# A change to a kernel

A Trainium2 kernel in Tile. Each change is traced through the code before it is run; then its result is given, and at the end why.

## The reference

~~~python
import numpy as np
import jax
import jax.numpy as jnp
def _softmax(x, axis=-1):
    return jax.nn.softmax(x, axis=axis)
def _gelu(x):
    return jax.nn.gelu(x, approximate=True)
def _silu(x):
    return jax.nn.silu(x)
def _sigmoid(x):
    return jax.nn.sigmoid(x)
def _layernorm(x, axis=-1, eps=1e-05):
    m = jnp.mean(x, axis=axis, keepdims=True)
    v = jnp.var(x, axis=axis, keepdims=True)
    return (x - m) / jnp.sqrt(v + eps)
def _scatter_add(tgt, idx, src, axis=0):
    return tgt.at[idx].add(src)
def _segment_sum(src, seg, n):
    return jax.ops.segment_sum(src, seg, n)
kernel_name = 'mk_seq_postln_d1_jaxref_r8_41ce86'
def setup_inputs(seed: int=0):
    np.random.seed(seed)
    _w = jnp.asarray
    def _L0_attn_setup():
        import jax, jax.numpy as jnp
        import numpy as np
        HEADS = 16
        DIM_HEAD = 64
        B, T, C = (4, 256, 128)
        def apply_rope(x):
            d = x.shape[-1]
            seq_len = x.shape[1]
            inv_freq = 1.0 / 10000.0 ** (jnp.arange(0, d, 2, dtype=jnp.float32) / d)
            pos = jnp.arange(seq_len, dtype=jnp.float32)
            ang = pos[:, None] * inv_freq[None, :]
            sin = jnp.sin(ang)[None]
            cos = jnp.cos(ang)[None]
            x1, x2 = (x[..., 0::2], x[..., 1::2])
            rot = jnp.stack([x1 * cos - x2 * sin, x1 * sin + x2 * cos], axis=-1)
            return rot.reshape(x.shape)
        key = jax.random.key(seed)
        ks = jax.random.split(key, 6)
        inner = HEADS * DIM_HEAD
        w = 0.02
        return {'x': jax.random.normal(ks[0], (B, T, C), dtype=jnp.float32), 'Wq': jax.random.normal(ks[1], (C, inner), dtype=jnp.float32) * w, 'Wk': jax.random.normal(ks[2], (C, inner), dtype=jnp.float32) * w, 'Wv': jax.random.normal(ks[3], (C, inner), dtype=jnp.float32) * w, 'Wo': jax.random.normal(ks[4], (inner, C), dtype=jnp.float32) * w, 'bo': jnp.zeros((C,), dtype=jnp.float32)}
    _L0_attn_in = _L0_attn_setup()
    def _L0_ffn_setup():
        import jax, jax.numpy as jnp
        import numpy as np
        B, S, H, E, K, I = (4, 256, 128, 8, 2, 512)
        GATE_EPS = 1e-06
        LN_EPS = 1e-05
        key = jax.random.key(seed)
        k0, k1, k2, k3 = jax.random.split(key, 4)
        x = jax.random.normal(k0, (B, S, H), jnp.float32)
        gate_w = jax.random.normal(k1, (E, H), jnp.float32) * np.float32(np.sqrt(2.0 / (H + E)))
        expert_bias = jnp.zeros((E,), jnp.float32)
        w_up = jax.random.normal(k2, (E, I, H), jnp.float32) * np.float32(np.sqrt(2.0 / (H + I)))
        w_down = jax.random.normal(k3, (E, H, I), jnp.float32) * np.float32(np.sqrt(2.0 / (H + I)))
        return {'x': x, 'gate_w': gate_w, 'expert_bias': expert_bias, 'w_up': w_up, 'w_down': w_down}
    _L0_ffn_in = _L0_ffn_setup()
    _d = {'L0_attn_x': _L0_attn_in['x'], 'L0_attn_Wq': _L0_attn_in['Wq'], 'L0_attn_Wk': _L0_attn_in['Wk'], 'L0_attn_Wv': _L0_attn_in['Wv'], 'L0_attn_Wo': _L0_attn_in['Wo'], 'L0_attn_bo': _L0_attn_in['bo'], 'L0_ffn_gate_w': _L0_ffn_in['gate_w'], 'L0_ffn_expert_bias': _L0_ffn_in['expert_bias'], 'L0_ffn_w_up': _L0_ffn_in['w_up'], 'L0_ffn_w_down': _L0_ffn_in['w_down']}
    _x0 = _d['L0_attn_x']
    _d['L0_attn_x'] = jax.random.normal(jax.random.fold_in(jax.random.key(seed), 1), (8, 512, 128), dtype=_x0.dtype)
    del _x0
    return _d
def reference(L0_attn_x, L0_attn_Wq, L0_attn_Wk, L0_attn_Wv, L0_attn_Wo, L0_attn_bo, L0_ffn_gate_w, L0_ffn_expert_bias, L0_ffn_w_up, L0_ffn_w_down):
    def _L0_attn_ref(x, Wq, Wk, Wv, Wo, bo):
        import jax, jax.numpy as jnp
        import numpy as np
        HEADS = 16
        DIM_HEAD = 64
        B, T, C = (4, 256, 128)
        def apply_rope(x):
            d = x.shape[-1]
            seq_len = x.shape[1]
            inv_freq = 1.0 / 10000.0 ** (jnp.arange(0, d, 2, dtype=jnp.float32) / d)
            pos = jnp.arange(seq_len, dtype=jnp.float32)
            ang = pos[:, None] * inv_freq[None, :]
            sin = jnp.sin(ang)[None]
            cos = jnp.cos(ang)[None]
            x1, x2 = (x[..., 0::2], x[..., 1::2])
            rot = jnp.stack([x1 * cos - x2 * sin, x1 * sin + x2 * cos], axis=-1)
            return rot.reshape(x.shape)
        b, t, c = x.shape
        h, d = (HEADS, DIM_HEAD)
        scale = d ** (-0.5)
        def split_heads(z):
            return z.reshape(b, t, h, d).transpose(0, 2, 1, 3).reshape(b * h, t, d)
        q = split_heads(x @ Wq)
        k = split_heads(x @ Wk)
        v = split_heads(x @ Wv)
        q = apply_rope(q)
        k = apply_rope(k)
        sim = jnp.einsum('bid,bjd->bij', q, k) * scale
        causal = jnp.tril(jnp.ones((t, t), dtype=bool))
        sim = jnp.where(causal[None], sim, -jnp.inf)
        attn = jax.nn.softmax(sim, axis=-1)
        out = jnp.einsum('bij,bjd->bid', attn, v)
        out = out.reshape(b, h, t, d).transpose(0, 2, 1, 3).reshape(b, t, h * d)
        return out @ Wo + bo
    def _L0_ffn_ref(x, gate_w, expert_bias, w_up, w_down):
        import jax, jax.numpy as jnp
        import numpy as np
        B, S, H, E, K, I = (4, 256, 128, 8, 2, 512)
        GATE_EPS = 1e-06
        LN_EPS = 1e-05
        logits = jnp.einsum('bsh,eh->bse', x, gate_w) + expert_bias
        weights = jax.nn.softmax(logits, axis=-1)
        top_w, top_i = jax.lax.top_k(weights, K)
        top_w = top_w / (jnp.sum(top_w, axis=-1, keepdims=True) + GATE_EPS)
        sparse_w = jnp.sum(jax.nn.one_hot(top_i, E, dtype=weights.dtype) * top_w[..., None], axis=-2)
        out = jnp.zeros_like(x)
        for e in range(E):
            h = jax.nn.gelu(jnp.einsum('bsh,ih->bsi', x, w_up[e]), approximate=False)
            y = jnp.einsum('bsi,hi->bsh', h, w_down[e])
            out = out + sparse_w[..., e:e + 1] * y
        mu = jnp.mean(out, axis=-1, keepdims=True)
        var = jnp.mean(jnp.square(out - mu), axis=-1, keepdims=True)
        out = (out - mu) * jax.lax.rsqrt(var + LN_EPS)
        return out + x
    x = L0_attn_x
    x = _layernorm(x + _L0_attn_ref(x, L0_attn_Wq, L0_attn_Wk, L0_attn_Wv, L0_attn_Wo, L0_attn_bo), axis=-1)
    x = _layernorm(x + _L0_ffn_ref(x, L0_ffn_gate_w, L0_ffn_expert_bias, L0_ffn_w_up, L0_ffn_w_down), axis=-1)
    return x
_drawn_inputs = setup_inputs
def setup_inputs(seed=0):
    import zlib
    import numpy as np
    out = dict(_drawn_inputs(seed))
    spreads = {'L0_attn_bo': (0.0, 0.1), 'L0_ffn_expert_bias': (0.0, 0.1)}
    factors = {'L0_attn_Wq': 8.0, 'L0_attn_Wk': 8.0}
    for name, (base, spread) in spreads.items():
        noise = np.random.default_rng([zlib.crc32(name.encode()), seed]).standard_normal(out[name].shape)
        drawn = base * np.exp(spread * noise) if base else spread * noise
        out[name] = jnp.asarray(drawn.astype(out[name].dtype))
    for name, factor in factors.items():
        out[name] = (out[name] * factor).astype(out[name].dtype)
    return out
~~~

## The kernel

This version passes the check below. Parts that the changes do not touch are left out, as marked.

~~~python
from contextlib import ExitStack
import numpy as np
import concourse.bass as bass
import concourse.tile as tile
from concourse import mybir
from concourse._compat import with_exitstack
from concourse.bass import IndirectOffsetOnAxis
from concourse.masks import make_identity
F32 = mybir.dt.float32
F16 = mybir.dt.float16
BF16 = mybir.dt.bfloat16
I32 = mybir.dt.int32
U32 = mybir.dt.uint32
AF = mybir.ActivationFunctionType
ALU = mybir.AluOpType
AX = mybir.AxisListType
P = 128
B, T, C = 8, 512, 128
NT = T // P
HEADS, HD = 16, 64
INNER = HEADS * HD
NPAIR = HEADS // 2
E, I, K = 8, 512, 2
NI = I // P
TOK = B * T
SX = 16.0
SW = 1024.0
SQ = 8.0
SO = 64.0
MS = 16.0
EXPC = 64.0
BIG = 256.0
VW = HD + 2
QA, QB, KA, KB = range(4)
# ... lines 35 to 42 stand in the diff
    return ap.unsqueeze(axis).to_broadcast(shape)
@with_exitstack
def moe_transformer_kernel(ctx: ExitStack, tc: tile.TileContext, x, xT, wq, wk, wv, wo, bo, gwT, ebias, wuT, wdT, ropec, ropes, out, dbg=None):
    nc = tc.nc
    PS = bass.MemoryType.PSUM
    cpool = ctx.enter_context(tc.tile_pool(name="cpool", bufs=1))
    dpool = ctx.enter_context(tc.tile_pool(name="dpool", bufs=1, space=bass.MemoryType.DRAM))
    ident = cpool.tile([P, P], F32, tag="ident", name="ident")
    make_identity(nc, ident)
    cosT = cpool.tile([P, T], F32, tag="cosT", name="cosT")
    sinT = cpool.tile([P, T], F32, tag="sinT", name="sinT")
    nc.sync.dma_start(cosT, ropec)
    nc.sync.dma_start(sinT, ropes)
    cmask = cpool.tile([P, T], F32, tag="cmask", name="cmask")
    nc.gpsimd.memset(cmask, 0.0)
    nc.gpsimd.affine_select(
        cmask[:, T - P :], cmask[:, T - P :], pattern=[[-1, P]], compare_op=ALU.is_ge, fill=-1.0e30, base=0, channel_multiplier=1
    )
    triu = cpool.tile([P, P], BF16, tag="triu", name="triu")
    nc.gpsimd.memset(triu, 1.0)
    nc.gpsimd.affine_select(triu, triu, pattern=[[1, P]], compare_op=ALU.is_gt, fill=0.0, base=0, channel_multiplier=-1)
    ones16 = cpool.tile([P, P], BF16, tag="ones16", name="ones16")
    nc.gpsimd.memset(ones16, 1.0)
    iota8 = cpool.tile([P, E], F32, tag="iota8", name="iota8")
    nc.gpsimd.iota(iota8, pattern=[[1, E]], base=0, channel_multiplier=0, allow_small_or_imprecise_dtypes=True)
    toki = cpool.tile([P, B * NT], F32, tag="toki", name="toki")
    nc.gpsimd.iota(toki, pattern=[[P * K, B * NT]], base=0, channel_multiplier=K, allow_small_or_imprecise_dtypes=True)
    gw = cpool.tile([P, E], F32, tag="gw", name="gw")
# ... lines 71 to 86 stand in the diff
    nc.vector.tensor_scalar_mul(identb, ident, BIG)
    dmask = cpool.tile([P, P], F16, tag="dmask", name="dmask")
    nc.gpsimd.memset(dmask, 0.0)
    nc.gpsimd.affine_select(dmask, dmask, pattern=[[1, P]], compare_op=ALU.is_ge, fill=-60000.0, base=0, channel_multiplier=-1)
    mhalf = cpool.tile([P, 4 * NT], F32, tag="mhalf", name="mhalf")
    nc.gpsimd.memset(mhalf, -0.5)
    X1 = dpool.tile([TOK, C], F32, tag="X1", name="X1")
    bo_b = cpool.tile([P, C], F32, tag="bo_b", name="bo_b")
    nc.sync.dma_start(bo_b, bo.unsqueeze(0).to_broadcast([P, C]))
    wqkv_h = cpool.tile([P, 3, INNER], F16, tag="wqkv_h", name="wqkv_h")
    wqkv_l = cpool.tile([P, 3, INNER], F16, tag="wqkv_l", name="wqkv_l")
    wo32 = cpool.tile([P, NPAIR, C], F32, tag="wo32", name="wo32")
    nc.sync.dma_start(wo32, wo.rearrange("(p r) c -> r p c", r=P))
    SYNC = mybir.DependencyInfo(mybir.DependencyClass.Sync, mybir.DependencyReason.DATA)
    groups = {"d": [], "z": []}
    def scatter(key, dst, idx, src):
        i = nc.gpsimd.indirect_dma_start(
            out=dst[:, :], out_offset=IndirectOffsetOnAxis(ap=idx.bitcast(U32), axis=0), in_=src, in_offset=None,
        ).ins
        tc.declare_no_dep(i, group=key, reason="the rows of any two scatters differ")
        tc.add_to_no_dep_group(key, i)
        groups[key].append(i)
    def after_scatters(key, i):
        for w in groups[key]:
            tc.add_manual_dep(i.ins, w.name, SYNC, reason="reads rows that any scatter wrote")
    attn = ctx.enter_context(ExitStack())
    stage = attn.enter_context(tc.tile_pool(name="stage", bufs=2))
    p2 = attn.enter_context(tc.tile_pool(name="p2", bufs=2))
    psp = attn.enter_context(tc.tile_pool(name="psp", bufs=2, space=PS))
    def split(dst_h, dst_l, src, scale):
        nc.scalar.activation(dst_h, src, AF.Copy, scale=scale)
        nc.vector.scalar_tensor_tensor(dst_l, src, scale, dst_h, ALU.mult, ALU.subtract)
    for i, w in enumerate((wq, wk, wv)):
        for hf in range(2):
            cs = slice(hf * T, hf * T + T)
            st = stage.tile([P, T], F32, tag="st", name="st")
            nc.sync.dma_start(st, w[:, cs])
            split(wqkv_h[:, i, cs], wqkv_l[:, i, cs], st, SW)
    NS, NV = 6, 5
    ST, VH, VL = [], [], []
    for i in range(NS):
        S = cpool.tile([P, 2, 4, T], F16, tag=f"S{i}", name=f"S{i}")
        ST.append(S)
        nc.gpsimd.memset(S[HD:P, :, QB], EXPC)
        nc.gpsimd.memset(S[HD:P, :, KB], 0.0)
        nc.gpsimd.memset(S[HD : HD + 2, :, KB], EXPC)
        nc.gpsimd.memset(S[HD : HD + 1, :, KB], -MS)
    for i in range(NV):
        VH.append(cpool.tile([P, NT, 2, VW], F16, tag=f"VH{i}", name=f"VH{i}"))
        VL.append(cpool.tile([P, NT, 2, HD], F16, tag=f"VL{i}", name=f"VL{i}"))
        nc.gpsimd.memset(VH[i][:, :, :, HD:], 1.0)
    xs = {}
    def load_x(b):
        st = stage.tile([P, T], F32, tag="st", name="st")
        nc.sync.dma_start(st, xT[:, b * T : b * T + T])
        xh = p2.tile([P, T], F16, tag="xh", name=f"xh{b}")
        xl = p2.tile([P, T], F16, tag="xl", name=f"xl{b}")
        split(xh, xl, st, SX)
        xs[b] = (xh, xl)
        yield
    XR = {}
    def load_xr(b):
        xr = p2.tile([P, NT, C], F32, tag="xr", name=f"xr{b}")
        nc.sync.dma_start(xr, x[b].rearrange("(t p) c -> p t c", p=P))
        yield
        nc.gpsimd.tensor_tensor(xr, xr, bc(bo_b, 1, NT), ALU.add)
        XR[b] = xr
    TT = {}
    KLO = nc.gpsimd
    def stage_proj(p):
        b, pr = divmod(p, NPAIR)
        xh, xl = xs[b]
        cs = slice(pr * P, pr * P + P)
        if p % 2 == 0:
            TT[p // 2] = (
                p2.tile([P, 4, T], F32, tag="t1", name=f"t1{p}"),
                p2.tile([P, 4, T], F32, tag="t2", name=f"t2{p}"),
            )
        t1, t2 = TT[p // 2]
        for t in range(2):
# ... lines 167 to 171 left out
            nc.vector.tensor_tensor(t1[:, i], ps, cosT, ALU.mult)
            nc.vector.tensor_tensor(t2[:, i], ps, sinT, ALU.mult)
            yield
            yield
        if p % 2 == 1:
            for r in range(2):
                nc.gpsimd.dma_start(t1[r:P:2], t2[1 - r : P : 2], accum_op=ALU.add)
        yield
    def stage_x(p):
        t1 = TT[p // 2][0][:, 2 * (p % 2) : 2 * (p % 2) + 2]
        yield
        yield
        yield
        X = p2.tile([P, 4, T], F16, tag="X", name=f"X{p}")
        nc.scalar.copy(X[:, 1:3], t1)
        yield
        nc.vector.tensor_tensor(X[:, 0], t1[:, 0], X[:, 1], ALU.subtract)
        KLO.tensor_tensor(X[:, 3], t1[:, 1], X[:, 2], ALU.subtract)
        yield
        yield
        S = ST[p % NS]
        for h in range(2):
            hs = slice(h * HD, h * HD + HD)
            nc.sync.dma_start(S[0:HD, h], X[hs])
            nc.sync.dma_start(S[HD:P, h, 0:4:2], X[hs, 1:3])
        yield
    def stage_v(p):
        b, pr = divmod(p, NPAIR)
        xh, xl = xs[b]
        cs = slice(pr * P, pr * P + P)
        ps = psp.tile([P, NT, P], F32, tag="proj", name="ps")
        for t in range(NT):
            ts = slice(t * P, t * P + P)
# ... lines 205 to 210 left out
        nc.scalar.activation(vh, vv, AF.Copy, scale=SO / (SX * SW))
        nc.vector.scalar_tensor_tensor(vl, vv, SO / (SX * SW), vh, ALU.mult, ALU.subtract)
        yield
    def stage_max(p):
        S = ST[p % NS]
        M = p2.tile([P, 2, NT], F32, tag="M", name=f"M{p}")
        i = 0
        for qt in (3, 2, 1, 0):
            for a in range(2):
# ... lines 220 to 222 left out
                scr = p2.tile([P, T], BF16, tag="scr", name="scr")
                nc.vector.tensor_tensor_reduce(
                    out=scr[:, :n], in0=ps[:, :n], in1=cmask[:, T - n :], scale=1.0, scalar=-1.0e30,
                    op0=ALU.add, op1=ALU.max, accum_out=M[:, a, qt : qt + 1],
                )
                i += 1
                if i in (1, 3, 5):
                    yield
        yield
        M16 = p2.tile([P, 2 * NT], F16, tag="M16", name=f"M16{p}")
        nc.vector.tensor_scalar_mul(M16, M.rearrange("p a t -> p (a t)"), 1.0 / MS)
        yield
        pt = psp.tile([2 * NT, P], F16, tag="smax", name="smaxT")
        nc.tensor.transpose(pt, M16, ident16)
        MT = p2.tile([2 * NT, P], F16, tag="MT", name=f"MT{p}")
        nc.scalar.copy(MT, pt)
        yield
        for a in range(2):
            nc.sync.dma_start(S[HD : HD + 1, a, QB, :], MT[a * NT : a * NT + NT])
        yield
    BANKS = [[(0, 0, 0)], [(1, 0, 0)], [(0, 1, 0), (0, 3, 384)], [(1, 1, 0), (1, 3, 384)], [(0, 2, 0), (1, 2, 256)]]
    LOC = {(a, kt): (bk, off) for bk, regs in enumerate(BANKS) for a, kt, off in regs}
    PB = {}
    def stage_scores(p):
        S = ST[p % NS]
        Ph = p2.tile([P, 5, T], F16, tag="Ph", name=f"Ph{p}")
        Pl = p2.tile([P, 5, T], F16, tag="Pl", name=f"Pl{p}")
        PB[p] = (Ph, Pl)
        for bk, regs in enumerate(BANKS):
            ps = psp.tile([P, T], F32, tag="st", name="st")
            for a, kt, off in regs:
                n = T - kt * P
                ks = slice(kt * P, kt * P + P)
                nc.tensor.matmul(ps[:, off : off + n], S[:, a, KA, ks], S[:, a, QA, kt * P :], start=True, stop=False)
                nc.tensor.matmul(ps[:, off : off + n], S[:, a, KB, ks], S[:, a, QB, kt * P :], start=False, stop=False)
                nc.tensor.matmul(ps[:, off : off + P], identb, dmask, start=False, stop=True)
            P32 = p2.tile([P, T], F32, tag="P32", name="P32", bufs=4)
            nc.scalar.activation(P32, ps, AF.Exp, scale=0.125 / (SQ * SQ))
            nc.scalar.activation(Ph[:, bk], ps, AF.Exp, scale=0.125 / (SQ * SQ))
            eng = nc.vector if bk in DVE_BANKS else nc.gpsimd
            eng.tensor_tensor(Pl[:, bk], P32, Ph[:, bk], ALU.subtract)
            yield
    OB = {}
    def stage_av(p):
        Ph, Pl = PB.pop(p)
        vh, vl = VH[p % NV], VL[p % NV]
        o = p2.tile([P, NT, 2 * HD], F32, tag="o", name=f"o{p}")
        OB[p] = o
        yield
        for qp in range(2):
            po = psp.tile([P, 2, 2, VW], F32, tag="po", name="po", bufs=1)
            for i in range(2):
                qt = 2 * qp + i
                for a in range(2):
                    for kt in range(qt + 1):
                        bk, off = LOC[a, kt]
                        c0 = off + (qt - kt) * P
                        ph = Ph[:, bk, c0 : c0 + P]
                        pl = Pl[:, bk, c0 : c0 + P]
                        nc.tensor.matmul(po[:, i, a], ph, vh[:, kt, a], start=(kt == 0), stop=False)
                        nc.tensor.matmul(po[:, i, a, 0:HD], ph, vl[:, kt, a], start=False, stop=False)
                        nc.tensor.matmul(po[:, i, a], pl, vh[:, kt, a], start=False, stop=(kt == qt))
                if qp == 1 and i == 0:
                    yield
            rec = p2.tile([P, 4, 1], F32, tag="rec", name="rec")
            pv = po.rearrange("p i a d -> p (i a) d")
            nc.vector.reciprocal(rec, pv[:, :, HD : HD + 1])
            ov = o[:, 2 * qp : 2 * qp + 2].rearrange("p i (a d) -> p (i a) d", d=HD)
            for i in range(4):
                nc.scalar.activation(ov[:, i], pv[:, i, 0:HD], AF.Copy, scale=rec[:, i])
            yield
        yield
    PY = {}
    def stage_wo(p):
        b, pr = divmod(p, NPAIR)
        o = OB.pop(p)
        yield
        pt = psp.tile([P, T], F32, tag="proj", name="pt")
        for t in range(NT):
            nc.tensor.transpose(pt[:, t * P : t * P + P], o[:, t], ident)
        ot = p2.tile([P, T], F32, tag="oT", name=f"oT{p}")
        nc.scalar.copy(ot, pt)
        yield
        yield
        yield
        if pr == 0:
            PY[b] = psp.tile([P, NT, C], F32, tag="py", name=f"py{b}", bufs=1)
        py = PY[b]
        for t in range(NT):
# ... lines 312 to 331 stand in the diff
        py = PY.pop(b)
        y = XR.pop(b)
        nc.vector.scalar_tensor_tensor(y, py, 1.0 / SO, y, ALU.mult, ALU.add)
        yield
        xb = p2.tile([P, NT, C], F32, tag="xb", name=f"xb{b}")
        layer_norm(xb, y, "a")
        nc.sync.dma_start(X1[b * T : b * T + T, :].rearrange("(t p) c -> p t c", p=P), xb)
        if dbg is not None:
            nc.sync.dma_start(dbg[b].rearrange("(t p) c -> p t c", p=P), xb)
        yield
        yield from stage_route(b, xb)
    def expert_weights(e):
        st = stage.tile([P, 2, I], F32, tag="ew", name="ew", bufs=1)
        nc.sync.dma_start(st[:, 0], wuT[:, e * I : e * I + I])
        nc.sync.dma_start(st[:, 1], wdT[:, e].rearrange("p b c -> p (b c)"))
        w16 = stage.tile([P, 2, 2, I], F16, tag="w16", name="w16", bufs=1)
        for i in range(2):
            split(w16[:, i, 0], w16[:, i, 1], st[:, i], SW)
            yield
        nc.sync.dma_start(W16[e], w16.rearrange("p a b c -> p (a b c)"))
    def stage_route(b, xb):
        D = p2.tile([P, NT, DW], F16, tag="D", name=f"D{b}")
        nc.vector.tensor_scalar_mul(D[:, :, 0:C], xb, SX)
        nc.vector.scalar_tensor_tensor(D[:, :, C : 2 * C], xb, SX, D[:, :, 0:C], ALU.mult, ALU.subtract)
        pt = psp.tile([P, NT, P], F32, tag="proj", name="pt")
        for t in range(NT):
            nc.tensor.transpose(pt[:, t], xb[:, t], ident)
        xt = p2.tile([P, NT, P], F32, tag="o", name="xt")
        nc.scalar.copy(xt, pt)
        yield
        pl = psp.tile([P, NT, E], F32, tag="proj", name="pl")
        for t in range(NT):
            nc.tensor.matmul(pl[:, t], xt[:, t], gw, start=True, stop=True)
        L = p2.tile([P, NT, E], F32, tag="L", name="L")
        nc.vector.tensor_tensor(L, pl, bc(eb_b, 1, NT), ALU.add)
        yield
        m8 = p2.tile([P, NT, 8], F32, tag="m8", name="m8")
        i8 = p2.tile([P, NT, 8], U32, tag="i8", name="i8")
        for t in range(NT):
            nc.vector.max(m8[:, t], L[:, t])
            nc.vector.max_index(i8[:, t], m8[:, t], L[:, t])
        ex = p2.tile([P, NT, E], F32, tag="ex", name="ex")
        nc.vector.tensor_tensor(ex, m8, m8[:, :, 0:1].to_broadcast([P, NT, E]), ALU.subtract)
        nc.scalar.activation(ex, ex, AF.Exp)
        yield
        z = p2.tile([P, NT], F32, tag="z", name="z")
        nc.vector.tensor_reduce(z, ex, AX.X, ALU.add)
        den = p2.tile([P, NT], F32, tag="den", name="den")
# ... lines 380 to 391 stand in the diff
        Cc = p2.tile([P, NT, E], BF16, tag="Cc", name="Cc")
        nc.vector.tensor_tensor(Cc, O[:, :, 0], O[:, :, 1], ALU.add)
        yield
        pk = psp.tile([P, NT + 1, E], F32, tag="proj", name="pk")
        for t in range(NT + 1):
            for t2 in range(t):
                nc.tensor.matmul(pk[:, t], ones16, Cc[:, t2], start=(t2 == 0), stop=(t == NT and t2 == NT - 1))
            if t < NT:
                nc.tensor.matmul(pk[:, t], triu, Cc[:, t], start=(t == 0), stop=True)
        rk = p2.tile([P, NT, E], F32, tag="rk", name="rk")
        nc.vector.tensor_tensor(rk, pk[:, 0:NT], bc(base, 1, NT), ALU.add)
        nc.vector.scalar_tensor_tensor(rk, bc(iota8, 1, NT), float(CAP), rk, ALU.mult, ALU.add)
        nc.vector.tensor_tensor(base, pk[:, NT], base, ALU.add)
        nc.vector.tensor_tensor(O, O, bc(rk, 2, K), ALU.mult)
        sl = p2.tile([P, NT, K], F32, tag="sl", name="sl")
        nc.vector.tensor_reduce(sl, O, AX.X, ALU.add)
        si = p2.tile([P, NT, K], I32, tag="si", name="si")
        nc.vector.tensor_copy(si, sl)
        for t in range(NT):
            for k in range(K):
                scatter("d", Dbuf, si[:, t, k : k + 1], D[:, t, :])
                yield
    NP = B * NPAIR
    todo = []
    live = []
    for _ in load_x(0):
        pass
    ORDER = (stage_scores, stage_av, stage_max, stage_x, stage_proj, stage_wo, stage_v)
    LAG = {stage_proj: -7, stage_x: -5, stage_max: -2, stage_v: -1, stage_scores: 0, stage_av: 1, stage_wo: 2}
    if True:
        for s in range(-7, NP + 3):
            q = s + 7
            if q % NPAIR == 6 and q // NPAIR + 1 < B:
                todo.insert(0, load_x(q // NPAIR + 1))
            if s >= 0 and s % NPAIR == 4 and s // NPAIR < B:
                todo.insert(0, load_xr(s // NPAIR))
            if q >= 0 and q % 5 == 3 and q // 5 < E:
                todo.append(expert_weights(q // 5))
            if s - 3 >= 0 and (s - 3) % NPAIR == NPAIR - 1:
                todo.append(stage_post((s - 3) // NPAIR))
            for fn in ORDER:
                p = s - LAG[fn]
                if 0 <= p < NP:
                    live.append((ORDER.index(fn), fn(p)))
            live.sort(key=lambda t: t[0])
            for _ in range(5):
                live = [t for t in live if next(t[1], "end") != "end"]
                if todo and next(todo[0], "end") == "end":
                    todo.pop(0)
        for g in todo + [expert_weights(e) for e in range((NP + 11) // 5, E)]:
            for _ in g:
                pass
# ... lines 444 to 460 stand in the diff
    V.tensor_reduce(tl, big, AX.X, ALU.add)
    V.tensor_copy(ci[:, 0:1], tl[:, 0:1])
    for e in range(1, E):
        V.tensor_tensor(ci[:, e : e + 1], ci[:, e - 1 : e], tl[:, e : e + 1], ALU.add)
    V.tensor_tensor(ce, ci, tl, ALU.subtract)
    lastt = tt("lastt", (1,))
    V.tensor_scalar_add(lastt, ci[:, E - 1 : E], -1.0)
    jj, over = tt("jj"), tt("over")
    V.tensor_scalar(jj, jt, lastt, None, ALU.min)
    V.tensor_scalar(over, jt, lastt, 1.0e6, ALU.is_gt, ALU.mult)
    G = tt("G", (NTILE, E))
    ex_, nj, cj = tt("ex_"), tt("nj"), tt("cj")
    V.tensor_tensor(G, bc(jj, 2, E), bc(ci, 1, NTILE), ALU.is_ge)
    V.tensor_reduce(ex_, G, AX.X, ALU.add)
    V.tensor_tensor(G, bc(ex_, 2, E), bc(iota8, 1, NTILE), ALU.is_equal)
    G2 = tt("G2", (NTILE, E))
    V.tensor_tensor(G2, G, bc(base, 1, NTILE), ALU.mult)
# ... lines 478 to 554 stand in the diff
    s = np.float32(SQ / (SX * SW))
    cos = np.repeat(np.cos(ang).T, 2, axis=0) * s
    sin = np.repeat(np.sin(ang).T, 2, axis=0) * s
    sin[1::2] *= -1
    cos = np.concatenate([cos, cos], axis=0).astype(np.float32)
    sin = np.concatenate([sin, sin], axis=0).astype(np.float32)
    return cos, sin
_OUTS = [((B, T, C), 'float32')]
def layout(inputs):
    a = {k: np.asarray(v) for k, v in inputs.items()}
    cos, sin = rope_tables()
    x = a['L0_attn_x']
    return {
        'x': x,
        'xT': x.reshape(TOK, C).T,
        'wq': a['L0_attn_Wq'],
        'wk': a['L0_attn_Wk'],
        'wv': a['L0_attn_Wv'],
        'wo': a['L0_attn_Wo'],
        'bo': a['L0_attn_bo'],
        'gwT': a['L0_ffn_gate_w'].T,
        'ebias': a['L0_ffn_expert_bias'],
        'wuT': a['L0_ffn_w_up'].transpose(2, 0, 1).reshape(C, E * I),
        'wdT': a['L0_ffn_w_down'].transpose(0, 2, 1).reshape(E, NI, P, C).transpose(2, 0, 1, 3),
        'ropec': cos,
        'ropes': sin,
    }
def kernel(**inputs):
    import concourse.bacc as _bacc
    import concourse.tile as _tile
    from concourse import mybir as _mybir
    from concourse.bass_utils import run_bass_kernel_spmd as _run
    nc = _bacc.Bacc("TRN2", target_bir_lowering=False, num_devices=1)
    arrays, args = {}, []
    for name, a in layout(inputs).items():
        a = np.ascontiguousarray(a)
        arrays[f"in_{name}_dram"] = a
        args.append(nc.dram_tensor(f"in_{name}_dram", a.shape, _mybir.dt.from_np(a.dtype), kind="ExternalInput").ap())
    for i, (shape, dtype) in enumerate(_OUTS):
        dt = _mybir.dt.from_np(np.dtype(dtype))
        args.append(nc.dram_tensor(f"out_{i}_dram", shape, dt, kind="ExternalOutput").ap())
    with _tile.TileContext(nc) as tc:
        moe_transformer_kernel(tc, *args)
    r = _run(nc, [arrays], core_ids=[0])
    got = tuple(r.results[0][f"out_{i}_dram"] for i in range(len(_OUTS)))
    return got[0]
~~~

## The check

Each version is built for the chip and then run in the instruction-level simulator with its race detector on. The run must end, and the outputs must be finite and agree with the reference within bounds. A version can fail by a data race, a semaphore race, a deadlock, NaN or inf, wrong values, a read of memory that it has not written, or a refusal by the build. The simulator fills memory that was never written with NaN and refuses most reads of bytes that still belong to an earlier tile. Tile gives a tile its slot at its first write; tiles of one tag take their slots in the order in which the code first writes them, while other ready work may be reordered; a deadlock over slots is found when the kernel is built.

## Change 1, to the kernel above

~~~diff
--- before.py
+++ after.py
@@ -35,8 +35,9 @@
 SH = 16.0
 CAP = B * T
 DVE_BANKS = (4,)
-NTILE = TOK * K // P + E - 1
-DW = 2 * C + 4
+MR = 2
+NTILE = TOK * K // (MR * P) + E - 1
+DW = 2 * C + 8
 def bc(ap, axis, n):
     shape = list(ap.shape)
     shape.insert(axis, n)
@@ -71,16 +72,15 @@
     nc.sync.dma_start(gw, gwT)
     eb_b = cpool.tile([P, E], F32, tag="eb_b", name="eb_b")
     nc.sync.dma_start(eb_b, ebias.unsqueeze(0).to_broadcast([P, E]))
-    wts = cpool.tile([P, B * NT, K], F32, tag="wts", name="wts")
     base = cpool.tile([P, E], F32, tag="base", name="base")
     nc.vector.memset(base, 0.0)
     Dbuf = dpool.tile([E * CAP, DW], F16, tag="Dbuf", name="Dbuf")
-    Zbuf = dpool.tile([TOK * K + NTILE * P, C], F32, tag="Zbuf", name="Zbuf")
+    Zbuf = dpool.tile([TOK * K + NTILE * MR * P, C], F32, tag="Zbuf", name="Zbuf")
     W16 = dpool.tile([E, P, 4 * I], F16, tag="W16", name="W16")
     fill = cpool.tile([P, DW], F16, tag="fill", name="fill")
     nc.vector.memset(fill, 0.0)
     for e in range(E):
-        nc.scalar.dma_start(Dbuf[e * CAP : e * CAP + P, :], fill)
+        nc.scalar.dma_start(Dbuf[e * CAP : e * CAP + MR * P, :].rearrange("(s p) d -> p s d", p=P), bc(fill, 1, MR))
     ident16 = cpool.tile([P, P], F16, tag="ident16", name="ident16")
     nc.vector.tensor_copy(ident16, ident)
     identb = cpool.tile([P, P], F16, tag="identb", name="identb")
@@ -312,20 +312,25 @@
             ts = slice(t * P, t * P + P)
             nc.tensor.matmul(py[:, t], ot[:, ts], wo32[:, pr], start=(pr == 0 and t == 0), stop=(pr == NPAIR - 1), skip_group_check=True)
         yield
+    def rsqrt_eps(mv, tag, pool):
+        G = nc.gpsimd
+        rs, ve, nt, nb = (pool.tile([P, NT], F32, tag=n + tag, name=n) for n in ("rs", "ve", "nt", "nb"))
+        G.tensor_scalar_add(ve, mv[:, :, 1], 1e-5)
+        G.tensor_tensor(rs, ve, mhalf[:, 0:NT], ALU.pow)
+        G.tensor_tensor(nt, rs, rs, ALU.mult)
+        G.tensor_tensor(nt, nt, ve, ALU.mult)
+        G.tensor_scalar(nt, nt, -0.5, 1.5, ALU.mult, ALU.add)
+        G.tensor_tensor(rs, rs, nt, ALU.mult)
+        G.tensor_tensor(nt, mv[:, :, 0], rs, ALU.mult)
+        G.tensor_scalar_mul(nb, nt, -1.0)
+        return rs, nb
     def layer_norm(dst, src, tag, p2=p2):
         st6 = p2.tile([P, NT, 6], F32, tag="st6" + tag, name="st6")
         mv = p2.tile([P, NT, 2], F32, tag="mv" + tag, name="mv")
         for t in range(NT):
             nc.vector.bn_stats(st6[:, t], src[:, t])
             nc.vector.bn_aggr(mv[:, t], st6[:, t])
-        rs = p2.tile([P, NT], F32, tag="rs" + tag, name="rs")
-        ve = p2.tile([P, NT], F32, tag="ve" + tag, name="ve")
-        nt = p2.tile([P, NT], F32, tag="nt" + tag, name="nt")
-        nc.vector.tensor_scalar_add(ve, mv[:, :, 1], 1e-5)
-        nc.gpsimd.tensor_tensor(rs, ve, mhalf[:, 0:NT], ALU.pow)
-        nc.vector.tensor_tensor(nt, rs, rs, ALU.mult)
-        nc.vector.scalar_tensor_tensor(nt, nt, -0.5, ve, ALU.mult, ALU.mult)
-        nc.vector.scalar_tensor_tensor(rs, nt, 1.5, rs, ALU.add, ALU.mult)
+        rs, _ = rsqrt_eps(mv, tag, p2)
         for t in range(NT):
             nc.vector.tensor_scalar(dst[:, t], src[:, t], mv[:, t, 0:1], rs[:, t : t + 1], ALU.subtract, ALU.mult)
     def stage_post(b):
@@ -380,12 +385,12 @@
         nc.vector.tensor_tensor(den, ex[:, :, 0], ex[:, :, 1], ALU.add)
         nc.vector.scalar_tensor_tensor(den, z, 1e-6, den, ALU.mult, ALU.add)
         nc.vector.reciprocal(den, den)
-        nc.vector.tensor_tensor(wts[:, b * NT : b * NT + NT], ex[:, :, 0:K], bc(den, 2, K), ALU.mult)
         ef = p2.tile([P, NT, K], F32, tag="ef", name="ef")
         nc.vector.tensor_copy(ef, i8[:, :, 0:K])
         meta = D[:, :, 2 * C :].bitcast(F32)
         nc.vector.tensor_copy(meta[:, :, 0], toki[:, b * NT : b * NT + NT])
         nc.vector.tensor_copy(meta[:, :, 1], ef[:, :, 0])
+        nc.vector.scalar_tensor_tensor(meta[:, :, 2:4], ex[:, :, 0:K], 1.0 / (SH * SW), bc(den, 2, K), ALU.mult, ALU.mult)
         yield
         O = p2.tile([P, NT, K, E], F32, tag="O", name="O")
         nc.vector.tensor_tensor(O, iota8[:, None, None, :].to_broadcast([P, NT, K, E]), bc(ef, 3, E), ALU.is_equal)
@@ -444,17 +449,19 @@
     attn.close()
     mpool = ctx.enter_context(tc.tile_pool(name="mpool", bufs=3))
     tpool = ctx.enter_context(tc.tile_pool(name="tpool", bufs=1))
-    mps = ctx.enter_context(tc.tile_pool(name="mps", bufs=2, space=PS))
+    moe = ctx.enter_context(ExitStack())
+    mps = moe.enter_context(tc.tile_pool(name="mps", bufs=2, space=PS))
     def tt(name, shape=(NTILE,), dt=F32):
         return tpool.tile([P, *shape], dt, tag=name, name=name)
     V = nc.vector
-    i128 = tt("i128", (32 * (CAP // 4096) or CAP // P,))
-    NB_ = CAP // P
-    nc.gpsimd.iota(i128, pattern=[[P, NB_]], base=0, channel_multiplier=0, allow_small_or_imprecise_dtypes=True)
-    jt, pj, dum = tt("jt"), tt("pj"), tt("dum")
+    RT = MR * P
+    NB_ = CAP // RT
+    i128 = tt("i128", (NB_,))
+    nc.gpsimd.iota(i128, pattern=[[RT, NB_]], base=0, channel_multiplier=0, allow_small_or_imprecise_dtypes=True)
+    jt, pj, dum = tt("jt"), tt("pj", (NTILE, MR)), tt("dum", (NTILE, MR))
     nc.gpsimd.iota(jt, pattern=[[1, NTILE]], base=0, channel_multiplier=0, allow_small_or_imprecise_dtypes=True)
-    nc.gpsimd.iota(pj, pattern=[[0, NTILE]], base=0, channel_multiplier=1, allow_small_or_imprecise_dtypes=True)
-    nc.gpsimd.iota(dum, pattern=[[P, NTILE]], base=TOK * K, channel_multiplier=1, allow_small_or_imprecise_dtypes=True)
+    nc.gpsimd.iota(pj, pattern=[[0, NTILE], [P, MR]], base=0, channel_multiplier=1, allow_small_or_imprecise_dtypes=True)
+    nc.gpsimd.iota(dum, pattern=[[RT, NTILE], [P, MR]], base=TOK * K, channel_multiplier=1, allow_small_or_imprecise_dtypes=True)
     big = tt("big", (E, NB_))
     V.tensor_tensor(big, bc(base, 2, NB_), bc(i128, 1, E), ALU.is_gt)
     tl, ci, ce = tt("tl", (E,)), tt("ci", (E,)), tt("ce", (E,))
@@ -478,77 +485,127 @@
     V.tensor_reduce(nj, G2, AX.X, ALU.add)
     V.tensor_tensor(G2, G, bc(ce, 1, NTILE), ALU.mult)
     V.tensor_reduce(cj, G2, AX.X, ALU.add)
-    thr, s0, r, val = tt("thr"), tt("s0"), tt("r"), tt("val")
+    thr, s0, s1, r, val = tt("thr"), tt("s0"), tt("s1"), tt("r", (NTILE, MR)), tt("val", (NTILE, MR))
     V.tensor_tensor(thr, jj, cj, ALU.subtract)
-    V.tensor_scalar_mul(thr, thr, float(P))
-    V.tensor_scalar_add(s0, nj, -float(P))
-    V.tensor_tensor(s0, s0, thr, ALU.min)
+    V.tensor_scalar_mul(thr, thr, float(RT))
+    V.scalar_tensor_tensor(s0, nj, -float(RT), thr, ALU.add, ALU.min)
     V.tensor_scalar_max(s0, s0, 0.0)
-    V.tensor_tensor(r, s0, pj, ALU.add)
-    V.tensor_tensor(thr, thr, over, ALU.add)
-    V.tensor_tensor(thr, r, thr, ALU.is_ge)
-    V.tensor_tensor(val, r, nj, ALU.is_lt)
-    V.tensor_tensor(val, val, thr, ALU.mult)
-    V.scalar_tensor_tensor(s0, ex_, float(CAP), s0, ALU.mult, ALU.add)
+    V.scalar_tensor_tensor(s1, ex_, float(CAP), s0, ALU.mult, ALU.add)
     ti = tt("ti", (NTILE, 2), I32)
-    V.tensor_copy(ti[:, :, 0], s0)
+    V.tensor_copy(ti[:, :, 0], s1)
     V.tensor_copy(ti[:, :, 1], ex_)
     SP = [mybir.EngineType.SP]
     why = "the table is built in range on the chip"
-    for j in range(NTILE):
-        row = nc.values_load(ti[0:1, j, 0:1], engines=SP, min_val=0, max_val=E * CAP - P, skip_runtime_bounds_check_because=why)
+    DT, WT, XT, HT, IX, WX = {}, {}, {}, {}, {}, {}
+    def moe_load(j):
+        row = nc.values_load(ti[0:1, j, 0:1], engines=SP, min_val=0, max_val=E * CAP - RT, skip_runtime_bounds_check_because=why)
         ei = nc.values_load(ti[0:1, j, 1:2], engines=SP, min_val=0, max_val=E - 1, skip_runtime_bounds_check_because=why)
-        Dt = mpool.tile([P, DW], F16, tag="Dt", name=f"Dt{j}")
-        after_scatters("d", nc.sync.dma_start(Dt, Dbuf[bass.ds(row, P), :]))
-        w = mpool.tile([P, 2, 2, I], F16, tag="w", name=f"w{j}")
-        nc.sync.dma_start(w.rearrange("p a b c -> p (a b c)"), W16[bass.ds(ei, 1)].rearrange("e p c -> p (e c)"))
-        meta = Dt[:, 2 * C :].bitcast(F32)
-        ia = mpool.tile([P, 1], F32, tag="ia", name="ia")
-        ii = mpool.tile([P, 1], I32, tag="ii", name="ii")
-        V.scalar_tensor_tensor(ia, meta[:, 1:2], ex_[:, j : j + 1], meta[:, 0:1], ALU.not_equal, ALU.add)
-        V.scalar_tensor_tensor(ia, ia, dum[:, j : j + 1], val[:, j : j + 1], ALU.subtract, ALU.mult)
-        V.tensor_tensor(ii, ia, dum[:, j : j + 1], ALU.add)
-        pt = mps.tile([P, 2, P], F16, tag="pt", name="pt")
+        DT[j] = mpool.tile([P, MR, DW], F16, tag="Dt", name=f"Dt{j}", bufs=6)
+        after_scatters("d", nc.sync.dma_start(DT[j], Dbuf[bass.ds(row, RT), :].rearrange("(s p) d -> p s d", p=P)))
+        WT[j] = mpool.tile([P, 2, 2, I], F16, tag="w", name=f"w{j}", bufs=6)
+        nc.sync.dma_start(WT[j].rearrange("p a b c -> p (a b c)"), W16[bass.ds(ei, 1)].rearrange("e p c -> p (e c)"))
+    def moe_in(j):
+        Dt = DT.pop(j)
+        pt = mps.tile([P, 2, MR, P], F16, tag="pt", name="pt")
         for i in range(2):
-            nc.tensor.transpose(pt[:, i], Dt[:, i * C : i * C + C], ident16)
-        xt = mpool.tile([P, 2, P], F16, tag="xt", name="xt")
-        V.tensor_copy(xt, pt)
-        ph = mps.tile([P, NI, P], F32, tag="ph", name="ph")
-        for ib in range(NI):
-            bs = slice(ib * P, ib * P + P)
-            nc.tensor.matmul(ph[:, ib], w[:, 0, 0, bs], xt[:, 0], start=True, stop=False)
-            nc.tensor.matmul(ph[:, ib], w[:, 0, 0, bs], xt[:, 1], start=False, stop=False)
-            nc.tensor.matmul(ph[:, ib], w[:, 0, 1, bs], xt[:, 0], start=False, stop=True)
-        h = mpool.tile([P, NI, P], F32, tag="h", name="h")
-        nc.scalar.activation(h, ph, AF.Gelu, scale=1.0 / (SX * SW))
-        hh = mpool.tile([P, NI, P], F16, tag="hh", name="hh")
-        hl = mpool.tile([P, NI, P], F16, tag="hl", name="hl")
-        V.tensor_scalar_mul(hh, h, SH)
-        V.scalar_tensor_tensor(hl, h, SH, hh, ALU.mult, ALU.subtract)
-        py = mps.tile([P, C], F32, tag="py", name="py")
-        for ib in range(NI):
-            bs = slice(ib * P, ib * P + P)
-            nc.tensor.matmul(py, hh[:, ib], w[:, 1, 0, bs], start=(ib == 0), stop=False)
-            nc.tensor.matmul(py, hl[:, ib], w[:, 1, 0, bs], start=False, stop=False)
-            nc.tensor.matmul(py, hh[:, ib], w[:, 1, 1, bs], start=False, stop=(ib == NI - 1))
-        y = mpool.tile([P, C], F32, tag="y", name="y")
-        nc.scalar.activation(y, py, AF.Copy, scale=1.0 / (SH * SW))
-        scatter("z", Zbuf, ii[:, 0:1], y)
-    for b in range(B):
+            for m in range(MR):
+                nc.tensor.transpose(pt[:, i, m], Dt[:, m, i * C : i * C + C], ident16)
+        XT[j] = mpool.tile([P, 2, MR * P], F16, tag="xt", name="xt")
+        nc.scalar.copy(XT[j].rearrange("p i n -> p (i n)"), pt.rearrange("p i m n -> p (i m n)"))
+        meta = Dt[:, :, 2 * C :].bitcast(F32)
+        ia = mpool.tile([P, MR], F32, tag="ia", name="ia")
+        IX[j] = mpool.tile([P, MR], I32, tag="ii", name="ii")
+        V.scalar_tensor_tensor(ia, meta[:, :, 1], ex_[:, j : j + 1], meta[:, :, 0], ALU.not_equal, ALU.add)
+        V.tensor_tensor(ia, ia, val[:, j], ALU.mult)
+        V.tensor_tensor(IX[j], ia, dum[:, j], ALU.add)
+        WX[j] = mpool.tile([P, 2, MR], F32, tag="wx", name="wx")
+        for k, op in enumerate((ALU.is_equal, ALU.not_equal)):
+            V.scalar_tensor_tensor(WX[j][:, k], meta[:, :, 1], ex_[:, j : j + 1], meta[:, :, 2 + k], op, ALU.mult)
+        V.tensor_tensor(WX[j][:, 0], WX[j][:, 0], WX[j][:, 1], ALU.add)
+    def moe_up(j):
+        w, xt = WT[j], XT.pop(j)
+        h = mpool.tile([P, NI, RT], F32, tag="h", name="h")
+        hh = mpool.tile([P, NI, RT], F16, tag="hh", name="hh")
+        hl = mpool.tile([P, NI, RT], F16, tag="hl", name="hl")
+        for g in range(NI // 2):
+            ph = mps.tile([P, 2, RT], F32, tag="ph", name="ph", bufs=4)
+            for i in range(2):
+                bs = slice((2 * g + i) * P, (2 * g + i) * P + P)
+                nc.tensor.matmul(ph[:, i], w[:, 0, 0, bs], xt[:, 0], start=True, stop=False)
+                nc.tensor.matmul(ph[:, i], w[:, 0, 0, bs], xt[:, 1], start=False, stop=False)
+                nc.tensor.matmul(ph[:, i], w[:, 0, 1, bs], xt[:, 0], start=False, stop=True)
+            gs = slice(2 * g, 2 * g + 2)
+            nc.scalar.activation(h[:, gs], ph, AF.Gelu, scale=1.0 / (SX * SW))
+            V.tensor_scalar_mul(hh[:, gs], h[:, gs], SH)
+            V.scalar_tensor_tensor(hl[:, gs], h[:, gs], SH, hh[:, gs], ALU.mult, ALU.subtract)
+        HT[j] = (hh, hl)
+    def moe_down(j):
+        w, (hh, hl), ii, wx = WT.pop(j), HT.pop(j), IX.pop(j), WX.pop(j)
+        py = mps.tile([P, MR, C], F32, tag="py", name="py")
+        y = mpool.tile([P, MR, C], F32, tag="y", name="y")
+        for m in range(MR):
+            ms = slice(m * P, m * P + P)
+            for ib in range(NI):
+                bs = slice(ib * P, ib * P + P)
+                nc.tensor.matmul(py[:, m], hh[:, ib, ms], w[:, 1, 0, bs], start=(ib == 0), stop=False)
+                nc.tensor.matmul(py[:, m], hh[:, ib, ms], w[:, 1, 1, bs], start=False, stop=False)
+                nc.tensor.matmul(py[:, m], hl[:, ib, ms], w[:, 1, 0, bs], start=False, stop=(ib == NI - 1))
+            nc.scalar.activation(y[:, m], py[:, m], AF.Copy, scale=wx[:, 0, m : m + 1])
+            scatter("z", Zbuf, ii[:, m : m + 1], y[:, m])
+    AHEAD = 4
+    for j in range(AHEAD):
+        moe_load(j)
+    V.tensor_tensor(r, bc(s0, 2, MR), pj, ALU.add)
+    V.tensor_tensor(thr, thr, over, ALU.add)
+    V.tensor_tensor(val, r, bc(thr, 2, MR), ALU.is_ge)
+    V.tensor_tensor(r, r, bc(nj, 2, MR), ALU.is_lt)
+    V.tensor_tensor(val, val, r, ALU.mult)
+    V.tensor_tensor(r, dum, val, ALU.mult)
+    V.tensor_tensor(dum, dum, r, ALU.subtract)
+    moe_in(0)
+    for j in range(NTILE + 1):
+        if j + AHEAD < NTILE:
+            moe_load(j + AHEAD)
+        if j + 1 < NTILE:
+            moe_in(j + 1)
+        if j < NTILE:
+            moe_up(j)
+        if j >= 1:
+            moe_down(j - 1)
+    moe.close()
+    def norm(dst, src, tag):
+        st6 = mpool.tile([P, NT, 6], F32, tag="st6" + tag, name="st6")
+        mv = mpool.tile([P, NT, 2], F32, tag="mv" + tag, name="mv")
+        for t in range(NT):
+            V.bn_stats(st6[:, t], src[:, t])
+            V.bn_aggr(mv[:, t], st6[:, t])
+        yield
+        rs, nb = rsqrt_eps(mv, tag, mpool)
+        yield
+        for t in range(NT):
+            nc.scalar.activation(dst[:, t], src[:, t], AF.Identity, scale=rs[:, t : t + 1], bias=nb[:, t : t + 1])
+        yield
+    def combine(b):
         z = mpool.tile([P, NT, K, C], F32, tag="zz", name=f"zz{b}")
         after_scatters("z", nc.sync.dma_start(z, Zbuf[b * T * K : (b + 1) * T * K, :].rearrange("(t p k) c -> p t k c", p=P, k=K)))
         xb = mpool.tile([P, NT, C], F32, tag="xb", name=f"xb{b}")
         nc.sync.dma_start(xb, X1[b * T : b * T + T, :].rearrange("(t p) c -> p t c", p=P))
+        yield
         m = mpool.tile([P, NT, C], F32, tag="m", name="m")
         f = mpool.tile([P, NT, C], F32, tag="f", name="f")
-        for t in range(NT):
-            g = b * NT + t
-            V.tensor_scalar(m[:, t], z[:, t, 0], wts[:, g, 0:1], None, ALU.mult)
-            V.scalar_tensor_tensor(m[:, t], z[:, t, 1], wts[:, g, 1:2], m[:, t], ALU.mult, ALU.add)
-        layer_norm(f, m, "b", mpool)
+        nc.gpsimd.tensor_tensor(m, z[:, :, 0], z[:, :, 1], ALU.add)
+        yield
+        yield from norm(f, m, "b")
         V.scalar_tensor_tensor(m, xb, 2.0, f, ALU.mult, ALU.add)
-        layer_norm(f, m, "c", mpool)
+        yield from norm(f, m, "c")
         nc.sync.dma_start(out[b].rearrange("(t p) c -> p t c", p=P), f)
+    run = []
+    b = 0
+    while b < B or run:
+        if b < B:
+            run.append(combine(b))
+            b += 1
+        run = [g for g in run if next(g, "end") != "end"]
 def rope_tables():
     inv = (1.0 / np.float32(10000.0) ** (np.arange(0, HD, 2, dtype=np.float32) / np.float32(HD))).astype(np.float32)
     ang = (np.arange(T, dtype=np.float32)[:, None] * inv[None, :]).astype(np.float32)
~~~

### Trace

**Step 1. The hunks.**
- Constants: `MR = 2`, `NTILE = 4096*2//256 + 7 = 39`, `DW = 264`.
- Setup: `wts` goes, `Zbuf` has 8192 + 39*256 rows, and the fill covers 256 rows per expert.
- `rsqrt_eps` is new, on `nc.gpsimd`, with tags `rs/ve/nt/nb`; `layer_norm` calls it.
- `stage_route`: the weights go into `meta[:, :, 2:4]` of `D`.
- Tile tables: `RT = 256`, `NB_ = 16`; `pj`, `dum`, `r`, `val` become `[P, 39, 2]`; `s1` is new.
- Expert loop: split into `moe_load`, `moe_in`, `moe_up`, `moe_down`; PSUM tags `pt`, `ph`, `py`.
- Tail: `moe.close()`, generators `norm` and `combine`.

**Step 2. Is 39 tiles enough?** The counts sum to 8192, so the sum of ceil(n/256) is at most floor((8192 + 8*255)/256) = 39. `big` compares `base` with 0, 256, ..., 3840, which gives ceil(n/256) up to n = 4096. Enough.

**Step 3. Does a load reach unwritten Dbuf rows?** `s0 = max(0, min(nj-256, thr))`. With nj >= 256 the window ends at or below nj, so only scattered rows are read. With nj < 256 it is rows 0 to 255, which the fill writes with zeros. The fill's destination `"(s p) d -> p s d"` is [128, 2, 264], and `bc(fill, 1, MR)` has the same shape with a repeated source, which the Trainium skill's DMA page permits. The highest row is 7*4096 + 3840 = `E*CAP - RT`, the stated maximum. `moe_load` keeps `after_scatters("d", ...)`, so every route scatter precedes each load.

**Step 4. Is every byte of `D` written before its scatter?** Columns 0:128 and 128:256 come from the two vector lines. The last 8 F16 are 4 F32: `meta 0` from `toki`, `meta 1` from `ef`, `meta 2:4` from the new `scalar_tensor_tensor`. Its operands `ex[:, :, 0:K]` and `bc(den, 2, K)` are both [128, 4, 2], after `reciprocal(den, den)`. The row is 528 bytes and meta starts at 512, so F32 alignment holds. All are written.

**Step 5. Do those bits matter as F16?** The low half of an F32 weight is arbitrary, so some halves have an F16 NaN pattern. The old indices, integers below 8192, never did. Computation reads meta only through `.bitcast(F32)`; the transposes take `i*C : i*C+C` with i up to 1, so columns 0 to 255. Only plain DMAs (scatter and load) move the pattern in F16. A DMA without a cast moves bytes. Whether the simulator inspects the values of a copy is not shown; this stays a small doubt under E.

**Step 6. Scatter indices.** `ia = 2*tok + (first != e)`, times `val`, plus `dum - dum*val`. A valid row gives 2*tok or 2*tok+1; an invalid one gives 8192 + 256j + 128m + p. For j=0, m=1, p=127 that is 8447; for j=38 the highest is 8192 + 9983 = 18175, the last row of `Zbuf`. Example nj=300: the second tile has thr=256, s0=44, and r from 44 to 255 fails `is_ge`, so no row is duplicated. Tiles past `lastt` get `over` = 1e6, all dummy. Every valid slot occurs once, so the no-dependency group claim holds. `s0` itself is kept for `r`, since `s1` took the expert offset. In-place `dum` is finished before `moe_in(0)` reads it.

**Step 7. Weights.** `wx[:, 0]` = (first==e)*meta2 + (first!=e)*meta3. The 1/(SH*SW) is inside meta, so `scale=wx[:, 0, m:m+1]`, an SBUF [P,1] operand, gives the weighted expert output. `combine` then adds `z[:, :, 0]` and `z[:, :, 1]` on GpSimd; both are in SBUF. This equals the former sum.

**Step 8. PSUM.** `pt` is 2*2*128*2 = 1024 bytes, one bank, times 2; `ph` is 2*256*4 = 2048 bytes, one bank, times 4; `py` is 1024 bytes, one bank, times 2. The total is 8 banks, and `attn.close()` frees the former ones. Within `ph`, group i=0 closes with `stop=True` before i=1 starts; clearing the bank's bits then leaves finished data alone. In `py`, m=1 starts after m=0 stopped, and the ScalarE read of `py[:, 0]` shares a bank with the matmuls of m=1; Tile orders pairs of engines on one bank. No collision. The ScalarE copy from `pt` reads F16 out of PSUM, which the PSUM page allows. Matmul width is 256, below 512.

**Step 9. Slots in the expert loop.** At j=5: load 9, in 6, up 5, down 4. `w` live: 4 to 9, six of six; load 9 takes the slot of 3, released by `moe_down(3)` at j=4. `Dt` live: 6 to 9. `ii` and `wx` live: 4, 5, 6, three of three; tile 6 follows 3, finished at j=4. `xt`: 5 and 6. `hh`/`hl`: 4 and 5. At j=39 only `moe_down(38)` runs. First trips: loads 0 to 3, in 0, load 4, in 1, up 0. Each pop finds its key.

**Step 10. Slots in the tail: does `xb` of b+3 block?** Generator b loads `xb` in round b and reads it last in round b+5, yet with 3 buffers `xb` of b+3 is first written in round b+3. So that DMA must wait for code traced later. Does b need anything of b+3? Every tag (`zz`, `xb`, `m`, `f`, `st6b`, `mvb`, `rsb`, `veb`, `ntb`, `nbb`, the `c` ones) is first written in ascending b, because one generator is started per round and `run` advances each once per round. Thus waits go only from later b to earlier b, and other ready work may pass the blocked DMA. There is no cycle. `m` (round b+1 to b+7) behaves the same way.

**Step 11. `rsqrt_eps`.** rs*(1.5 - 0.5*ve*rs*rs) is the same Newton step; nb = -mean*rs, so `Identity` with scale and bias gives (x-mean)*rs. All operands are in SBUF, so GpSimd may take them. `nb` is unused in `layer_norm`, harmless. The dependency from `bn_aggr` to GpSimd is Tile's. The final stage uses 2*xb + normalised sum, as the reference asks.

**Step 12. Space and ordering of Zbuf.** Attention growth is below 1 KiB while `wts` goes. Later pools sum to roughly 95 KiB beside roughly 83 KiB of `cpool`, well below 208. `combine` keeps `after_scatters("z", ...)`, traced after all 78 scatters.

**Step 13. Weighing.** No certain fault was found. The riskiest new access is the 256-row load, closed by the fill of `MR * P` rows and the `s0` clamp. The remaining doubts are F16 NaN patterns in copied metadata and the overlapped tail's slots. The forecast is a pass.

Verdict before the run: it passes the check (chance of passing: 77 in 100).

### Result

The version produced NaN or inf.

~~~text
NonfiniteError: D0_2693 has 18 nan elements, 0.05326704545454545%
~~~

## Trying a fix

Step 5 named it. 18 at 0.05326704545454545% makes 33792 elements, 128*264: one `D[:, t, :]` of tile `D0`, likely read by its scatter. F32 weight halves form F16 NaNs there. The route should store the weights as real F16 numbers, high plus remainder, within the same `DW`.

~~~diff
--- before.py
+++ after.py
@@ -391,5 +391,9 @@
         nc.vector.tensor_copy(meta[:, :, 0], toki[:, b * NT : b * NT + NT])
         nc.vector.tensor_copy(meta[:, :, 1], ef[:, :, 0])
-        nc.vector.scalar_tensor_tensor(meta[:, :, 2:4], ex[:, :, 0:K], 1.0 / (SH * SW), bc(den, 2, K), ALU.mult, ALU.mult)
+        wt = p2.tile([P, NT, K], F32, tag="wt", name="wt")
+        nc.vector.scalar_tensor_tensor(wt, ex[:, :, 0:K], SW, bc(den, 2, K), ALU.mult, ALU.mult)
+        wth = D[:, :, 2 * C + 4 : 2 * C + 6]
+        nc.vector.tensor_copy(wth, wt)
+        nc.vector.tensor_tensor(D[:, :, 2 * C + 6 : 2 * C + 8], wt, wth, ALU.subtract)
         yield
         O = p2.tile([P, NT, K, E], F32, tag="O", name="O")
@@ -519,7 +523,10 @@
         V.tensor_tensor(ia, ia, val[:, j], ALU.mult)
         V.tensor_tensor(IX[j], ia, dum[:, j], ALU.add)
+        wf = mpool.tile([P, MR, K], F32, tag="wf", name="wf")
+        V.tensor_tensor(wf, Dt[:, :, 2 * C + 4 : 2 * C + 6], Dt[:, :, 2 * C + 6 : 2 * C + 8], ALU.add)
+        V.tensor_scalar_mul(wf, wf, 1.0 / (SH * SW * SW))
         WX[j] = mpool.tile([P, 2, MR], F32, tag="wx", name="wx")
         for k, op in enumerate((ALU.is_equal, ALU.not_equal)):
-            V.scalar_tensor_tensor(WX[j][:, k], meta[:, :, 1], ex_[:, j : j + 1], meta[:, :, 2 + k], op, ALU.mult)
+            V.scalar_tensor_tensor(WX[j][:, k], meta[:, :, 1], ex_[:, j : j + 1], wf[:, :, k], op, ALU.mult)
         V.tensor_tensor(WX[j][:, 0], WX[j][:, 0], WX[j][:, 1], ALU.add)
     def moe_up(j):
~~~

The four weight halves are now finite F16 numbers; the F32 token index and expert keep bit patterns that are not F16 NaN. Weights times 1024 fit F16, and the pair keeps about 22 bits. `wt` and `wf` add under 200 bytes per partition, and each is used up inside one stage segment. What remains is a fault in the expert loop or tail that the early stop hid. Chance of passing: 82 in 100.

The patched version passed the check.

The run confirms that with the weights held as F16 numbers the check finds no NaN; it was not run on a chip. Of the weight halves, only the low ones could form an F16 NaN. The patch takes away the patterns that the check reports and keeps the change's tiling, but gives up exact F32 weights for about 22 bits and adds Vector instructions. A separate F32 buffer for the weights would keep them whole.

## Why change 1 failed

The deciding rule is that the simulator tests a moved operand in the dtype of the view through which it is read, here F16; the message and the passing run bear it out. Before the change the weights stayed in the F32 tile `wts` and never travelled in an F16 row. The Trainium skill's DMA page calls the default op a memcpy, and no dtype changes here, so a chip would copy the bits unharmed (not run).

The trace in hindsight. Step 5 reached the place and let it go: "Whether the simulator inspects the values of a copy is not shown; this stays a small doubt under E." It took what is harmless on the chip as probably accepted by the check, though the check's list of failures includes NaN or inf.

The count was available. There are 256 low halves per slice, roughly one in 32 with the NaN exponent if the bits are evenly spread, and 32 slices over all batches, so NaN patterns were practically certain. Only the simulator's test was open, and step 13 gave it too little weight.

Step 5's remark on the old rows is right: even numbers up to 8190 leave at most four fraction bits in the low half, so bits 14 to 10 never all become ones. The counts of steps 2, 6 and 8 hold. So does step 10: the patched version, which keeps that slot order, was built and passed.

To carry over. When values of another dtype are packed by `bitcast` into a tile of a float dtype such as F16, check every DMA that moves the tile under that dtype: this simulator reports NaN patterns in a moved operand, though a plain copy on the chip would not mind. Count how many elements can carry the pattern.
